# A change to a kernel

A Trainium2 kernel in Tile. Each change is traced through the code before it is run; then its result is given, and at the end why.

## The reference

~~~python
import numpy as np
import jax
import jax.numpy as jnp
def _softmax(x, axis=-1):
    return jax.nn.softmax(x, axis=axis)
def _gelu(x):
    return jax.nn.gelu(x, approximate=True)
def _silu(x):
    return jax.nn.silu(x)
def _sigmoid(x):
    return jax.nn.sigmoid(x)
def _layernorm(x, axis=-1, eps=1e-05):
    m = jnp.mean(x, axis=axis, keepdims=True)
    v = jnp.var(x, axis=axis, keepdims=True)
    return (x - m) / jnp.sqrt(v + eps)
def _scatter_add(tgt, idx, src, axis=0):
    return tgt.at[idx].add(src)
def _segment_sum(src, seg, n):
    return jax.ops.segment_sum(src, seg, n)
kernel_name = 'mk_cond_resid_d1_seqx_r4_8c6c49'
def setup_inputs(seed: int=0):
    np.random.seed(seed)
    _w = jnp.asarray
    def _rec_inputs():
        import jax
        import jax.numpy as jnp
        _rk = jax.random.key(seed)
        x = -0.0002928 + 1 * jax.random.normal(jax.random.fold_in(_rk, 1), (64, 64, 256), jnp.float32)
        _lenS = 64 - jax.random.randint(jax.random.fold_in(_rk, 7), (64,), 0, max(1, 64 // 4) + 1, jnp.int32)
        _lenS2 = 64 - jax.random.randint(jax.random.fold_in(_rk, 8), (64,), 0, max(1, 64 // 4) + 1, jnp.int32)
        cond_256 = -0.106481 + 1.03144 * jax.random.normal(jax.random.fold_in(_rk, 11), (64, 64), jnp.float32)
        return (x, cond_256)
    x, cond_256 = _rec_inputs()
    def _L0_cond_setup():
        import jax, jax.numpy as jnp
        import numpy as np
        TOP_K = 2
        EPS = 1e-06
        B, S, H, G, E, M = (2, 512, 256, 64, 8, 512)
        key = jax.random.key(seed)
        ks = jax.random.split(key, 16)
        s_h = 1.0 / np.sqrt(H)
        s_g = 1.0 / np.sqrt(G)
        s_m = 1.0 / np.sqrt(M)
        return {'x': jax.random.normal(ks[0], (B, S, H), jnp.float32), 'genre_embed': jax.random.normal(ks[1], (B, 1, G), jnp.float32), 'rms_w': jnp.ones((H,), jnp.float32), 'wg_W': jax.random.normal(ks[2], (H, E), jnp.float32) * s_h, 'wg_b': jnp.zeros((E,), jnp.float32), 'gg_W': jax.random.normal(ks[3], (G, E), jnp.float32) * s_g, 'gg_b': jnp.zeros((E,), jnp.float32), 'W1': jax.random.normal(ks[4], (E, H, M), jnp.float32) * s_h, 'b1': jnp.zeros((E, M), jnp.float32), 'W2': jax.random.normal(ks[5], (E, M, M), jnp.float32) * s_m, 'b2': jnp.zeros((E, M), jnp.float32), 'W3': jax.random.normal(ks[6], (E, M, H), jnp.float32) * s_m, 'b3': jnp.zeros((E, H), jnp.float32)}
    _L0_cond_all = _L0_cond_setup()
    _L0_cond_in = {k: v for k, v in _L0_cond_all.items() if k in ('rms_w', 'wg_W', 'wg_b', 'gg_W', 'gg_b', 'W1', 'b1', 'W2', 'b2', 'W3', 'b3')}
    del _L0_cond_all
    return {'x': x, 'cond_256': cond_256, 'L0_cond_rms_w': _L0_cond_in['rms_w'], 'L0_cond_wg_W': _L0_cond_in['wg_W'], 'L0_cond_wg_b': _L0_cond_in['wg_b'], 'L0_cond_gg_W': _L0_cond_in['gg_W'], 'L0_cond_gg_b': _L0_cond_in['gg_b'], 'L0_cond_W1': _L0_cond_in['W1'], 'L0_cond_b1': _L0_cond_in['b1'], 'L0_cond_W2': _L0_cond_in['W2'], 'L0_cond_b2': _L0_cond_in['b2'], 'L0_cond_W3': _L0_cond_in['W3'], 'L0_cond_b3': _L0_cond_in['b3']}
def reference(x, cond_256, L0_cond_rms_w, L0_cond_wg_W, L0_cond_wg_b, L0_cond_gg_W, L0_cond_gg_b, L0_cond_W1, L0_cond_b1, L0_cond_W2, L0_cond_b2, L0_cond_W3, L0_cond_b3):
    import jax
    import jax.numpy as jnp
    def _L0_cond_ref(x, genre_embed, rms_w, wg_W, wg_b, gg_W, gg_b, W1, b1, W2, b2, W3, b3):
        import jax, jax.numpy as jnp
        import numpy as np
        TOP_K = 2
        EPS = 1e-06
        E = W1.shape[0]
        var = jnp.mean(x * x, axis=-1, keepdims=True)
        xn = rms_w * (x * jax.lax.rsqrt(var + EPS))
        gate = xn @ wg_W + wg_b + (genre_embed @ gg_W + gg_b)
        gate_w = jax.nn.softmax(gate, axis=-1)
        topk_w, topk_i = jax.lax.top_k(gate_w, TOP_K)
        cw = jnp.sum(jax.nn.one_hot(topk_i, E, dtype=x.dtype) * topk_w[..., None], axis=-2)
        h1 = jax.nn.relu(jnp.einsum('bsh,ehm->bsem', x, W1) + b1)
        h2 = jax.nn.relu(jnp.einsum('bsem,emn->bsen', h1, W2) + b2)
        out_e = jnp.einsum('bsen,enh->bseh', h2, W3) + b3
        return jnp.einsum('bseh,bse->bsh', out_e, cw)
    x = x + _L0_cond_ref(x, cond_256[:, None, :], L0_cond_rms_w, L0_cond_wg_W, L0_cond_wg_b, L0_cond_gg_W, L0_cond_gg_b, L0_cond_W1, L0_cond_b1, L0_cond_W2, L0_cond_b2, L0_cond_W3, L0_cond_b3)
    return x
_drawn_inputs = setup_inputs
def setup_inputs(seed=0):
    import zlib
    import numpy as np
    out = dict(_drawn_inputs(seed))
    spreads = {'L0_cond_rms_w': (1.0, 0.2),
     'L0_cond_wg_b': (0.0, 0.1),
     'L0_cond_gg_b': (0.0, 0.1),
     'L0_cond_b1': (0.0, 0.32),
     'L0_cond_b2': (0.0, 0.1),
     'L0_cond_b3': (0.0, 0.1)}
    factors = {}
    for name, (base, spread) in spreads.items():
        noise = np.random.default_rng([zlib.crc32(name.encode()), seed]).standard_normal(out[name].shape)
        drawn = base * np.exp(spread * noise) if base else spread * noise
        out[name] = jnp.asarray(drawn.astype(out[name].dtype))
    for name, factor in factors.items():
        out[name] = (out[name] * factor).astype(out[name].dtype)
    return out
~~~

## The kernel

This version passes the check below. Parts that the changes do not touch are left out, as marked.

~~~python
from contextlib import ExitStack
import numpy as np
import concourse.bass as bass
import concourse.tile as tile
from concourse import mybir
from concourse.bass import ts
from concourse.masks import make_identity
from concourse._compat import with_exitstack
F32 = mybir.dt.float32
F16 = mybir.dt.float16
F32R = mybir.dt.float32r
I32 = mybir.dt.int32
# ... lines 13 to 17 left out
SHAPES = [
# ... lines 19 to 77 left out
):
    nc = tc.nc
    V = nc.vector
    P = 128
    B, S, H = x.shape
    G = cond.shape[1]
    E, _, M = W1.shape
    NT = B * S
    NI = NT // P
    TPB = 4
    NG = NI // TPB
    HC = H // P
    MC = M // P
    REP = P // B
    TOPK = 2
    NA = 8
    GA = NA // TPB
    NB = NI - NA
    BT = 128
    SQ = 32
    WQ = 8
    WT = BT // WQ
    WT2, WT4 = 2 * WT, 4 * WT
    NPAIR = NT * TOPK
    HALF = 2
    EXS = range(1, E, 3)
    SEL = slice(EXS.start, EXS.stop, EXS.step)
    FE = len(EXS)
    F = HALF * FE
# ... lines 107 to 109 left out
    NS = len(SHAPES)
    RING = 3
    SLOTS = 4
    GC = 16
# ... lines 114 to 120 left out
    const = ctx.enter_context(tc.tile_pool(name="const", bufs=1))
    wall = ctx.enter_context(tc.tile_pool(name="wall", bufs=1))
    psum = ctx.enter_context(tc.tile_pool(name="psum", bufs=1, space=bass.MemoryType.PSUM))
    PB = [psum.tile([P, 512], F32, tag=f"pb{k}", name=f"pb{k}") for k in range(8)]
    def buf(pool, shape, name, dt=F32):
        return pool.tile(shape, dt, tag=name, name=name)
    rings = {}
    def ring(pool, shape, tag, bufs, b, dt=F32):
        if tag not in rings:
            rings[tag] = [buf(pool, shape, f"{tag}_{k}", dt) for k in range(bufs)]
        return rings[tag][b % bufs]
    rwT = const.tile([P, HC], F32, name="rwT")
    wg_in = const.tile([P, HC, E], F32, name="wg_in")
    cond_sb = const.tile([B, G], F32, name="cond_sb")
    gg_sb = const.tile([G + 2, E], F32, name="gg_sb")
    b3_sb = const.tile([P, E, H], F32, name="b3_sb")
    w1r = [wall.tile([P, HC, M], F32, name=f"w1r{k}") for k in range(RING)]
    w2r = [wall.tile([P, MC, M], F32, name=f"w2r{k}") for k in range(RING)]
    w3r = [wall.tile([P, MC, H], F32, name=f"w3r{k}") for k in range(RING)]
    front = ExitStack()
    head = front.enter_context(tc.tile_pool(name="head", bufs=1, side="right", reuse_waits="tile"))
    xTh = head.tile([P, 4, TPB * P], F32, name="xTh")
# ... lines 143 to 149 stand in the diff
    make_identity(nc, ident)
    nc.gpsimd.dma_start(cond_sb, cond)
    nc.gpsimd.dma_start(gg_sb[G : G + 1, :], gg_b.unsqueeze(0))
    nc.gpsimd.dma_start(gg_sb[G + 1 : G + 2, :], wg_b.unsqueeze(0))
    one = const.tile([P, 1], F32, name="one")
    V.memset(one, 1.0)
    onesr, tri, ntri = (head.tile([P, P], F32R, name=a) for a in ("ones", "tri", "ntri"))
    V.tensor_copy(onesr, one.to_broadcast([P, P]))
# ... lines 158 to 161 left out
    neg = const.tile([P, 1], F32, name="neg")
    V.memset(neg, -1.0)
    nc.gpsimd.affine_select(
        out=ntri, in_=neg.to_broadcast([P, P]), pattern=[[1, P]], compare_op=ALU.is_ge, fill=0.0, base=0, channel_multiplier=-1
    )
    both = head.tile([P, P // 2], F32, name="both")
    nc.gpsimd.tensor_tensor(both, ident[:, 0 : P // 2], ident[:, P // 2 : P], ALU.add)
    fresh = head.tile([P, NB, E], F32, name="fresh")
    V.memset(fresh, 0.0)
    V.memset(fresh[:, :, 0:1], -BIG)
    iotx = head.tile([P, P, GC], F16, name="iotx")
    ohA = buf(head, [P, P, GC], "hotA", F16)
# ... lines 174 to 176 left out
    iot = const.tile([P, 1], F32, name="iot")
    nc.gpsimd.iota(iot, [[0, 1]], base=0, channel_multiplier=1, allow_small_or_imprecise_dtypes=True)
    eidx = const.tile([P, E], F32, name="eidx")
    nc.gpsimd.iota(eidx, [[1, E]], base=0, channel_multiplier=0, allow_small_or_imprecise_dtypes=True)
# ... lines 181 to 191 stand in the diff
    toka = const.tile([P, NA], F32, name="toka")
    nc.gpsimd.iota(toka, [[1, NA]], base=-OFFA, channel_multiplier=NI, allow_small_or_imprecise_dtypes=True)
    tokc = const.tile([P, NI], F32, name="tokc")
    nc.gpsimd.iota(tokc, [[1, NI]], base=1, channel_multiplier=NI, allow_small_or_imprecise_dtypes=True)
    tokv = const.tile([P, NI], F32, name="tokv")
    nc.gpsimd.tensor_scalar(tokv, tokc, float(NT // 2), float(-NT - 1), ALU.is_gt, ALU.mult)
    tok16 = const.tile([P, NI], F16, name="tok16")
    nc.gpsimd.tensor_tensor(tokv, tokv, tokc, ALU.add)
    nc.gpsimd.tensor_copy(tok16, tokv)
    nc.gpsimd.tensor_copy(tile16, tidx)
# ... lines 202 to 208 stand in the diff
        k = j % (NG - GA)
        nc.sync.dma_start(
            big[:, k : k + n], xr[:, j * TPB : (j + n) * TPB, :].rearrange("p (j k) h -> p j k h", j=n)
        )
    gx = head
    def t2(name, n, dt=F32):
        return buf(gx, [P, n], name, dt)
    def t3(name, n):
        return buf(gx, [P, n, E], name)
    def te(name, dt=F32):
        return buf(gx, [P, E], name, dt)
    cw8B = t3("cw8B", NI)
    warm, ggate = te("warm"), te("ggate")
    wg_sb = buf(gx, [P, HC, 32], "wg_sb")
    condT = buf(gx, [G + 2, B, REP], "condT")
    ss = t2("ss", NI)
    graw = t3("graw", NI)
    gTf = buf(wall, [P, SLOTS * H], "gTs")
    gTs = gTf[:, 0 : TPB * P]
    sqs = {"A": buf(gx, [P, H], "sqA", F16), "V": buf(gx, [P, H], "sqV", F16)}
    TB = [PB[k] for k in (0, 1, 2, 5, 4, 6)]
    def squares(i, eng):
        xi = xin[i // TPB][:, i % TPB, :]
        if eng == "A":
            nc.scalar.activation(sqs[eng], xi, AF.Square, accum_out=ss[:, i : i + 1])
        else:
            V.tensor_tensor_reduce(sqs[eng], xi, xi, 1.0, 0.0, ALU.mult, ALU.add, ss[:, i : i + 1])
# ... lines 236 to 251 left out
    def gates(c, bufs):
        for q, n in enumerate(bufs):
            nc.tensor.matmul(
# ... lines 255 to 258 left out
                stop=c == HC - 1,
            )
    def gates_2(bufs, bank):
        for q, ns in enumerate(bufs):
            for c, n in enumerate(ns):
                r = 32 * (2 * c + q)
                nc.tensor.matmul(bank[r : r + 32, :], lhsT=wg_sb[:, c, :], rhs=turned(n), start=True, stop=True)
    def upright_2(dst):
        gtp = dst[:, 0 : TPB * P // 2].rearrange("p (k r) -> p k r", k=TPB)
        for k in range(TPB):
            nc.tensor.matmul(gtp[:, k], lhsT=gTs[:, ts(k, P)], rhs=both, start=True, stop=True)
        return gtp.rearrange("p k (q e) -> p q k e", q=2)[:, :, :, 0:E]
    def upright():
        gtp = PB[7].rearrange("p (k r) -> p k r", k=TPB)
        for k in range(TPB):
            nc.tensor.transpose(gtp[:, k], gTs[:, ts(k, P)], ident)
        return gtp.rearrange("p k (q e) -> p q k e", q=TPB)[:, :, :, 0:E]
# ... lines 276 to 284 stand in the diff
            n = self.n
            self.t = {a: t2(f"{a}{z}", n) for a in ("var", "y", "t", "rstd", "den", "d2")}
            self.gate, self.w = t3(f"gate{z}", n), t3(f"w{z}", n)
            self.oh, self.pr = (buf(gx, [P, TOPK, n * E], f"{a}{z}") for a in ("oh", "pr"))
# ... lines 289 to 291 left out
            self.incr = buf(gx, [P, 1 + E * n], f"inc{z}", F32R)
            self.inc = self.incr.bitcast(F32)
            V.tensor_copy(self.incr[:, 0:1], fresh[:, 0, 1:2])
            self.off = PB[6 if z == "A" else 7][:, 448 : 448 + 2 * E + 1]
            self.adj, self.tot = self.off[:, 0:E], self.off[:, E : 2 * E + 1]
            self.cw8 = cw8B[:, i0:i1, :] if z == "B" else t3("cw8A", n)
            same = gTs[:, 0 : n * (E + 1)] if z == "B" else t2("same", n * (E + 1))
            self.same = same.rearrange("p (i e) -> p i e", i=n)
            if z == "A":
                V.memset(same, 0.0)
        def over_e(self, t):
            return t.unsqueeze(2).to_broadcast([P, self.n, E])
# ... lines 304 to 307 left out
        def norm(self, root, between=None):
# ... lines 309 to 323 left out
        def choose(self, raw):
            gate, left, rstd = self.gate, self.pr[:, 0], self.t["rstd"]
# ... lines 326 to 370 left out
        def pick(self, dst, es=slice(0, E)):
# ... lines 372 to 395 left out
    lo16A = t2("lo16A", GC, F16)
    mv1A = buf(gx, [P, GC, FE], "mv1A", F16)
    mvA = buf(gx, [P, GC, F], "mvA", F16)
    mvAh = mvA.rearrange("p g (e h) -> p g e h", h=HALF)
# ... lines 400 to 403 left out
    def load_weights(q, parts=(0, 1, 2)):
        e = EXS[q]
        for k in parts:
            dst, src = (
# ... lines 408 to 412 left out
    left = [NA + i for i in (0, 4, 5, 2, 3)] + list(range(NA + 8, NI - 3))
    late = list(range(NI - 3, NI))
    def some(n):
        for _ in range(n):
            squares(left.pop(0), "V")
    def first_part():
        rw2 = gTs[0:HC, 0:P]
# ... lines 420 to 422 left out
        nc.scalar.dma_start(rw2, rms_w.rearrange("(c p) -> c p", c=HC))
# ... lines 424 to 430 left out
        for k in range(3):
            V.memset(ring(run, [P, H], "xg", 3, k), 0.0)
        V.memset(cgR, 0.0)
# ... lines 434 to 443 stand in the diff
        turn_pe(0, 0, 0)
        nc.tensor.transpose(rwp, rw2, ident[:HC, :HC])
        V.tensor_copy(rwT, rwp)
        for c in range(HC):
            V.tensor_scalar(wg_sb[:, c, 0:E], wg_in[:, c, :], rwT[:, c : c + 1], None, ALU.mult)
        turn_copy(0, "V", 0)
        turn(0, 1, 1, "A", 1)
        turn(1, 0, 2, "V", 2)
        squares(TPB + 2, "A")
        turn(1, 1, 3, "A", 3)
        squares(TPB + 3, "A")
        squares(1, "A")
        nc.tensor.transpose(cps, cond_sb, ident[:B, :B])
        for i in (0, TPB, TPB + 1):
            squares(i, "V")
            if i == TPB:
                V.tensor_copy(condT[0:G], cps.unsqueeze(2).to_broadcast([G, B, REP]))
        for j in range(NG - GA, NG):
            load_x(j)
        nc.sync.dma_start(vecs[0 : E * MC, :], b1.rearrange("e (c p) -> (e c) p", p=P))
        nc.sync.dma_start(vecs[E * MC : 2 * E * MC, :], b2.rearrange("e (c p) -> (e c) p", p=P))
        load_weights(0, (0, 1))
        gates_2(((0, 1), (2, 3)), PB[3])
        nc.scalar.copy(gTs[:, 0 : 2 * P], PB[3][:, 0 : 2 * P])
        pA.norm(True, lambda: nc.scalar.copy(gTs[:, 2 * P :], PB[3][:, 2 * P :]))
        turn(GA, 0, 0, "A", 0)
# ... lines 470 to 472 left out
        chosen = pA.choose(upright_2(PB[4]))
        turn(GA + 1, 0, 1, "A", 1)
# ... lines 475 to 477 left out
        turn_pe(GA + 1, 1, 4)
        for q in (2, 3):
            turn(GA + q, 0, q, "A", q)
# ... lines 481 to 486 stand in the diff
            pA.ohe[:, :, SEL].rearrange("p k e i -> p k i e"),
            toka.unsqueeze(1).unsqueeze(3).to_broadcast([P, TOPK, NA, FE]),
            ALU.mult,
        )
# ... lines 491 to 496 stand in the diff
        for i in (6, 7):
            squares(NA + i, "A")
        V.scalar_tensor_tensor(
            pA.slot, pA.inc[:, 1:].rearrange("p (e i) -> p e i", e=E), -1.0 - MID, pA.along(pA.adj), ALU.add, ALU.add
# ... lines 501 to 509 stand in the diff
            hs = slice(g0, g0 + GH)
            V.tensor_tensor(
                ohA[:, :, hs], iotx[:, :, hs], lowA[:, hs].unsqueeze(1).to_broadcast([P, P, GH]), ALU.is_equal
            )
            for g in range(g0, g0 + GH):
                nc.tensor.matmul(tabA, lhsT=ohA[:, :, g], rhs=mvA[:, g, :], start=(g == 0), stop=(g == GC - 1))
        pA.totals()
        turn_copy(3, "A", 2)
        V.tensor_scalar(sa[:, 0:F], tabA, 0.0, float(NT), ALU.is_equal, ALU.mult)
        V.scalar_tensor_tensor(idxA, tabA, float(OFFA), sa[:, 0:F], ALU.add, ALU.add)
        V.tensor_copy(totA1, pA.tot)
    def other_loads():
        tick = nc.gpsimd.tensor_copy(t2("tick", 1), iot)
        load_weights(0, (2,))
        load_weights(1, (0,))
        tc.add_manual_dep(
            loads[2].ins,
            tick.ins.name,
            mybir.DependencyInfo(mybir.DependencyClass.Sync, mybir.DependencyReason.DATA),
            reason="the first tile's rows go first",
# ... lines 530 to 537 left out
    def second_part():
        for t in xgR:
            nc.gpsimd.memset(t[:, SLOTS - 1], 0.0)
        nc.gpsimd.tensor_copy(
            swap.rearrange("p (b k) -> p b k", k=NQ), ident.rearrange("p (k b) -> p b k", b=SQ)
        )
        j0 = GA + 4
        vps = PB[4][:, 384 : 384 + 2 * E * MC]
        pA.weights()
        some(1)
        nc.tensor.transpose(vps, vecs, ident[: 2 * E * MC, : 2 * E * MC])
        V.tensor_copy(vT.rearrange("p l e c -> p (l e c)"), vps)
        squares(NA + 1, "A")
        turn(j0, 0, 4, "A", 1)
        some(2)
        turn(j0 + 1, 0, 6, "A", 0)
        gates(1, range(4))
        nc.scalar.copy(gTs, PB[3])
        some(2)
        turn(j0, 1, 5, "V", 3)
        turn(j0 + 1, 1, 7, "V", 5)
        transpose_x(0)
# ... lines 560 to 571 stand in the diff
        )
    mms = []
    def table(n=TOPK * NI):
        while mms and mms[0][2] < n:
            lo, hi, g = mms.pop(0)
            nc.tensor.matmul(PB[7][:, 0:NREST], lhsT=lo, rhs=hi, start=(g == 0), stop=(g == TOPK * NI - 1))
    def token_numbers(half):
        cs = ts(half, NI // 2)
        nc.scalar.copy(tokw[:, cs], tok16[:, cs].unsqueeze(2).to_broadcast([P, NI // 2, NREST]))
    def rest():
        V.memset(pB.same[:, :, 0:1], 0.0)
        pB.norm(False)
        for _ in pB.choose(None):
            pass
        yield
        token_numbers(1)
        more, low = te("more"), buf(gx, [P, FE, NA], "low")
        V.tensor_tensor(more, totA1[:, 1:], totA1[:, 0:E], ALU.subtract)
        V.tensor_scalar(more[:, SEL], more[:, SEL], float(-HALF * BT), 0.0, ALU.add, ALU.max)
        V.tensor_scalar(
            low, pA.slot[:, SEL], HALF * BT - MID, float(-4 * NPAIR - HALF * BT), ALU.is_lt, ALU.mult
        )
        yield
        pB.ranks()
        pB.totals()
        mm, base, offs, nbf, top, key, rank, hf, sL = (
# ... lines 598 to 605 stand in the diff
            return t.unsqueeze(1).to_broadcast([P, E, E])
        def down(t):
            return t.unsqueeze(2).to_broadcast([P, E, E])
        V.tensor_tensor(mm, more, pB.tot[:, 1:], ALU.add)
        V.tensor_tensor(mm, mm, pB.tot[:, 0:E], ALU.subtract)
        V.tensor_scalar(nb_i, mm, float(BT - 1), None, ALU.add)
        V.scalar_tensor_tensor(key, mm, float(E), eidx, ALU.mult, ALU.subtract)
        V.tensor_scalar(nb_i, nb_i, BT.bit_length() - 1, None, ALU.arith_shift_right)
        V.tensor_tensor(cmp, across(key), down(key), ALU.is_gt)
        V.tensor_copy(nbf, nb_i)
        V.scalar_tensor_tensor(offs, pB.adj, -1.0, more, ALU.add, ALU.add)
        V.tensor_tensor(hot, cmp, across(nbf), ALU.mult)
        V.tensor_reduce(base, hot, AX.X, ALU.add)
        V.scalar_tensor_tensor(offs, base, float(BT), offs, ALU.mult, ALU.add)
        V.tensor_scalar(top, base, float(BT), MID, ALU.mult, ALU.add)
        V.tensor_tensor(pB.slot, pB.inc[:, 1:].rearrange("p (e i) -> p e i", e=E), pB.along(offs), ALU.add)
        V.tensor_tensor(pA.slot, pA.slot, pA.along(top), ALU.add)
        V.scalar_tensor_tensor(pA.slot[:, SEL], pA.slot[:, SEL], float(-HALF * BT), low, ALU.add, ALU.add)
# ... lines 624 to 639 left out
        for c in range(NCH):
            cols = slice(c * GC, (c + 1) * GC)
# ... lines 642 to 655 left out
            if c == 0:
# ... lines 657 to 662 left out
                for k in range(1, NCH):
                    his = hi16[:, k * GC : (k + 1) * GC]
                    nc.scalar.copy(wides[k], his.unsqueeze(2).to_broadcast([P, GC, NREST]))
# ... lines 666 to 671 left out
        table()
        V.tensor_scalar(sa, tab, 0.0, float(NT + 1), ALU.is_le, ALU.mult)
# ... lines 674 to 676 left out
        turned, idxf = PB[7][:, P : P + NREST], t2("idxf", NREST)
# ... lines 678 to 680 left out
        V.tensor_reduce(rank, cmp, AX.X, ALU.add)
        V.tensor_scalar(hf_i, hf_i, WQ.bit_length() - 1, None, ALU.arith_shift_right)
        V.tensor_tensor(hot, across(rank), down(eidx), ALU.is_equal)
# ... lines 684 to 690 stand in the diff
        V.scalar_tensor_tensor(okk, vm, 0.0, shp[:, :, 2 * E], ALU.is_equal, ALU.mult)
        V.tensor_tensor(viol, near, lower, ALU.is_le)
        V.tensor_reduce(vm, viol, AX.X, ALU.max)
        V.scalar_tensor_tensor(okk, vm, 0.0, okk, ALU.is_equal, ALU.mult)
        V.tensor_copy(idxG, turned)
        V.tensor_reduce(prio, okk, AX.X, ALU.max)
        V.tensor_scalar(nex, prio, -1.0, float(NS), ALU.mult, ALU.add)
        yield
    run = ctx.enter_context(tc.tile_pool(name="run", bufs=1))
    ww, ex, cgs = {}, {}, {}
    adds = []
    FIRST = [(0, 4), (4, 3)]
# ... lines 703 to 707 left out
    def shapes():
        head = [(b, n * WT, 0) for b, n in FIRST]
        at = FIRST[-1][0] + FIRST[-1][1]
        sure = -(-NSURE // E)
        for ws in SHAPES:
            arm, b0 = list(head), 0
            for r, w in enumerate(ws):
                n = -(-w // WT)
                b, some = b0, []
# ... lines 717 to 727 left out
    ARMS = list(shapes())
    plan = [(b, n * WT, 0) for b, n in FIRST] + [(FIRST[-1][0] + FIRST[-1][1], SLOTS * WT, 0)]
    def width(u):
        return BT if u < F else WQ * plan[u - F][1]
    def group(u):
        return u // HALF if u < F else F + plan[u - F][2]
    def follow(u):
        return u > F and group(u) == group(u - 1)
    def size(u):
        return (width(u) + BT - 1) // BT
    def paired(u):
        return size(u) > 1
    def tiles(u):
# ... lines 741 to 746 left out
    def slots(u):
        n = size(u)
        s0 = 0 if n > 2 else u * n % SLOTS
        return slice(s0, s0 + n)
    def index(b):
        return idxA[:, b : b + 1] if b < F else idxR[:, b - F : b - F + 1]
    def fetch(dst, src, b, at=None):
# ... lines 754 to 764 left out
    def gather(b):
        fetches.append(fetch(ring(run, [P, H], "xg", 3, b), xrows, b))
# ... lines 767 to 772 left out
    def gather_cw(u):
        for k, b in enumerate(tiles(u)):
            cg = cgs[b] = cgR[:, u % NCG, k]
            fetch(cg, (cwdA if b < F else cwdR)[:, :], b)
    xT = buf(run, [P, HC, SLOTS, BT], "xT")
# ... lines 778 to 791 left out
    def shuffle(u, j=None):
        h, s0 = half(u, j), slots(u).start
# ... lines 794 to 797 left out
    def transpose_x(u):
        bs, s0 = tiles(u), slots(u).start
        if u > F:
            q = slice(s0 * NQ, (s0 + size(u)) * NQ)
            V.transpose(
                xT.rearrange("p c s (k b) -> p (s k) c b", b=SQ)[:, q],
                shs.rearrange("p s k (a c) -> p (s k) c a", a=SQ)[:, q],
            )
            return
        tp = PB[4][:, 0 : HC * BT].rearrange("p (c t) -> p c t", c=HC)
        g = ring(run, [P, H], "xg", 3, bs[0]).rearrange("p (r c) -> p c r", c=HC)
        for c in range(HC):
            nc.tensor.transpose(tp[:, c], g[:, c], ident)
        nc.scalar.copy(xT[:, :, s0, :], tp)
    back = ExitStack()
    room = {}
    def turn_over():
        front.close()
        pool = ctx.enter_context(tc.tile_pool(name="late", bufs=1, side="right", reuse_waits="tile"))
        room["w2"] = [pool.tile([P, MC, M], F32R, name=f"w2{a}") for a in "hld"]
# ... lines 818 to 820 left out
    def expert(u, engine):
        b = tiles(u)[0]
        _, (e,) = nc.values_load_multi_w_load_instructions(
            ebt[b - F : b - F + 1, 0:1],
            engines=[engine],
            min_val=0,
            max_val=E - 1,
            skip_runtime_bounds_check_because="a count of E - 1 comparisons",
# ... lines 829 to 831 left out
    def stream_1(u, engine=mybir.EngineType.Activation):
        e = expert(u, engine)
        QUEUES[engine].dma_start(w1r[group(u) % RING], W1[e].rearrange("e (p c) m -> p (e c) m", c=HC))
    def stream_3(u, engine=mybir.EngineType.Activation):
        e = expert(u, engine)
        QUEUES[engine].dma_start(w3r[group(u) % RING], W3[e].rearrange("e (c p) h -> p (e c) h", p=P))
    def stream_2(u, engine=mybir.EngineType.Activation):
        e = expert(u, engine)
        QUEUES[engine].dma_start(w2r[group(u) % RING], W2[e].rearrange("e (c p) n -> p (e c) n", p=P))
# ... lines 841 to 847 left out
    def stage_1(u):
        if u < F:
            q = group(u)
            ww[u] = [w1r[q], vT[:, :, EXS[q], :], w2r[q], w3r[q]]
            return
        if follow(u):
            ex[u] = ex[u - 1]
            ww[u] = ww[u - 1][0:4]
            return
        e = ex[u] = expert(u, mybir.EngineType.DVE)
        bb = ring(run, [P, 2, MC], "bb", 3, group(u))
        V.tensor_copy(bb.unsqueeze(2), vT[:, :, e])
        k = group(u) % RING
        ww[u] = [w1r[k], bb, w2r[k], w3r[k]]
# ... lines 862 to 867 left out
    def scaled(u, eng="V"):
        for _ in scaling(u, eng):
            pass
    def scaling(u, eng):
        cws = []
        ww[u].append(cws)
        e = expert(u, mybir.EngineType.Activation) if eng == "A" and u >= F else ex.get(u)
        for k, b in enumerate(tiles(u)):
            cg = cgs.pop(b)
            bc = ring(run, [P, H], "bc", 4, turn_of(u, k))
            if u < F:
                e = EXS[group(u)]
# ... lines 880 to 882 left out
            if eng == "V":
                V.tensor_scalar(bc, b3e, cw, None, ALU.mult)
            else:
                nc.scalar.mul(bc, b3e, cw)
            cws.append((cw, bc))
# ... lines 888 to 917 stand in the diff
    def high_w(dst, src):
        nc.scalar.activation(dst[0], src, AF.Copy, scale=NEAR * FINE)
    def low_w(dst, src):
        V.scalar_tensor_tensor(dst[1], plain(dst[0]), -1.0 / FINE, src, ALU.mult, ALU.add)
    def span_w(dst):
        V.tensor_tensor(dst[2], plain(dst[0]), plain(dst[1]), ALU.subtract)
    def split_w(dst, src):
# ... lines 925 to 935 stand in the diff
        cs = slice(n * P, m * P)
        return [t[:, :, cs] for t in room["w2"]], ww[u][2][:, :, cs]
    def split_w2(u, n):
        split_w(*w2_of(u, n, n + 1))
    def xs_of(u, c=slice(0, HC)):
        return [t[:, c, 0 : width(u)] for t in xl]
    def cols_of(u):
        return xT[:, :, slots(u)].rearrange("p c s t -> p c (s t)")[:, :, 0 : width(u)]
    def high_rows(u):
        nc.scalar.activation(xs_of(u)[0], cols_of(u), AF.Copy, scale=NEAR)
    def low_rows(u):
        h, l, _ = xs_of(u)
        V.tensor_tensor(l, cols_of(u), plain(h), ALU.subtract)
    def span_rows(u):
        h, l, d = xs_of(u)
        V.scalar_tensor_tensor(d, plain(l), 1.0 / FINE, plain(h), ALU.mult, ALU.subtract)
# ... lines 952 to 958 left out
    def near(u, l, n):
        ws, xs = (w1l, xl) if l == 0 else (room["w2"], room["h1"])
        bank, k = PB[n][:, 0 : width(u)], HC if l == 0 else MC
# ... lines 962 to 971 left out
        nc.scalar.activation(bank, bank, AF.Identity, bias=ww[u][1][:, l, n : n + 1], scale=1.0 + 1.0 / FINE)
    def cross(u, l, n):
        ws, xs = (w1l, xl) if l == 0 else (room["w2"], room["h1"])
        bank, k = PB[n][:, 0 : width(u)], HC if l == 0 else MC
        for c in range(k):
            nc.tensor.matmul(
                bank,
                lhsT=ws[2][:, c, ts(n, P)],
# ... lines 980 to 984 left out
        if l == 0:
            nc.scalar.activation(hs_of(u, n)[0], bank, AF.Relu, scale=NEAR)
            lows(u, room["h1"], n)
        elif fine(u, ending[0]):
            nc.scalar.activation(room["h2"][0][:, n, 0 : width(u)], bank, AF.Relu, scale=NEAR)
            lows(u, room["h2"], n)
        else:
# ... lines 992 to 1010 stand in the diff
            return ring(run, [P, H], "xg", 3, u)
        if u in ends and k < 3:
            return ring(run, [P, H], "xg", 3, k)
        return ys[u % 2][:, slots(u).start + k]
    def sums(u, k):
        if u in ends:
            return PB[4 + k][:, 0:H]
        bank, part = (u % 2, 0) if size(u) == 1 else (k // 2, k % 2)
        return PB[5 + bank][:, ts(part, H)]
    def layer3(u, which=None, order=range(MC), part=range(MC)):
        w3 = ww[u][3]
        for k in which or range(size(u)):
            for i, n in enumerate(order):
                cols = within(u, k)
                if i in part:
                    nc.tensor.matmul(
                        sums(u, k)[0 : cols.stop - cols.start],
                        lhsT=native(u)[:, n, cols],
                        rhs=w3[:, n, :],
                        start=(i == 0),
                        stop=(i == MC - 1),
                    )
    def near3(u):
        for k in range(size(u)):
            cols = within(u, k)
# ... lines 1036 to 1045 left out
    def scale3(u):
        row = b3_sb[:, ex.pop(u)]
        for k in range(0, size(u), 2):
            n = min(2, size(u) - k)
            two = PB[5 + k // 2][:, 0 : n * H].rearrange("p (k h) -> p k h", k=n)
            V.scalar_tensor_tensor(two, two, 1.0 + 1.0 / FINE, row.to_broadcast([P, n, H]), ALU.mult, ALU.add)
    def cross3(u):
        for k in range(size(u)):
            cols = within(u, k)
            for n in range(MC):
                nc.tensor.matmul(
                    sums(u, k)[0 : cols.stop - cols.start],
                    lhsT=room["h2"][2][:, n, cols],
                    rhs=room["w3"][2][:, n, :],
                    start=False,
                    stop=n == MC - 1,
                    skip_group_check=True,
                )
        ww[u].append([(cgs.pop(b), None) for b in tiles(u)])
    def give(u, which=None):
# ... lines 1066 to 1072 stand in the diff
            cw, bc = cws[k]
            n = within(u, k).stop - k * BT
            y = y_of(u, k)
            if bc is None:
                nc.scalar.mul(y[0:n], sums(u, k)[0:n], cw[0:n])
            else:
                V.scalar_tensor_tensor(y[0:n], sums(u, k)[0:n], cw[0:n], bc[0:n], ALU.mult, ALU.add)
            given[u] += 1
            if F - 4 <= u < F:
                owed.append((b, y[0:n]))
            else:
                add_rows(b, y[0:n])
        if given[u] == len(bs):
            ww.pop(u)
    owed = []
    def pay():
        adds.append([])
        add_rows(*owed.pop(0))
    def add_rows(b, y):
        add = nc.gpsimd.indirect_dma_start(
            out=orows,
            out_offset=bass.IndirectOffsetOnAxis(ap=index(b)[0 : y.shape[0]], axis=0),
# ... lines 1095 to 1100 left out
        if b < F:
            for f in fills[1:]:
                tc.declare_no_dep(add.ins, f.ins, reason="the first F tiles hold tokens of the first part alone")
        behind = list(adds[-2]) if len(adds) > 1 else [fills[0]]
        if b >= F and not behind_fills:
# ... lines 1106 to 1112 stand in the diff
                a.ins.name,
                mybir.DependencyInfo(mybir.DependencyClass.Sync, mybir.DependencyReason.DATA),
                reason="a token's row is read and written back",
            )
        adds[-1].append(add)
    given = {}
# ... lines 1119 to 1170 stand in the diff
        for j in (0, 1):
# ... lines 1172 to 1186 stand in the diff
            gather_unit(u + 2)
            stow(u + 2)
        if u == F:
            gather_cw(F)
            pay()
        follows = u + 1 < last
        fresh_next = follows and not follow(u + 1)
        if follows:
            gather_cw(u + 1)
        if u == F + 1:
            pay()
        further = u > F and u + 3 < last
        if further:
            gather_unit(u + 3)
        n3, limbs = size(u - 1), fine(u - 1, last)
        fresh = u > F and not follow(u)
# ... lines 1203 to 1277 left out
        if u > F:
            near(u, 1, 2)
            near(u, 1, 3)
        for n in range(MC):
            cross(u, 1, n)
            if n == 1 and u == F:
                span_rows(u + 1)
            if n == 2 and hints:
                hints.pop()()
# ... lines 1287 to 1289 left out
    def close(u):
        ends.add(u)
        for k in range(size(u)):
            layer3(u, [k])
            give(u, [k])
# ... lines 1295 to 1303 stand in the diff
            if u == last - 2 and last - 1 > CUT:
                nc.gpsimd.drain()
    hints = []
    other = rest()
    def routing():
        next(other, None)
    CUT = F + 1
    ENGS = (
        mybir.EngineType.SP,
        mybir.EngineType.PE,
        mybir.EngineType.DVE,
        mybir.EngineType.Activation,
        mybir.EngineType.Pool,
    )
    ACT = mybir.EngineType.Activation
    with tc.manual_schedule():
        first_part()
        gather(0)
        other_loads()
        gather(1)
# ... lines 1324 to 1343 stand in the diff
    for k in tc.Switch(arm, len(ARMS), hint="tail"):
        for d, old in zip(kept, state):
            d.clear()
# ... lines 1347 to 1350 left out
        plan[:] = ARMS[k]
        last = F + len(plan)
        with tc.manual_schedule():
            steps(CUT, last + 1, last)
# ... lines 1355 to 1358 left out
_OUTS = [((64, 64, 256), "float32")]
def kernel(**inputs):
# ... lines 1361 to 1367 left out
    for name in _INS:
        a = _np.ascontiguousarray(inputs[name])
        arrays[f"in_{name}_dram"] = a
        args.append(nc.dram_tensor(f"in_{name}_dram", a.shape, _mybir.dt.from_np(a.dtype), kind="ExternalInput").ap())
    for i, (shape, dtype) in enumerate(_OUTS):
        dt = _mybir.dt.from_np(_np.dtype(dtype))
        args.append(nc.dram_tensor(f"out_{i}_dram", shape, dt, kind="ExternalOutput").ap())
# ... lines 1375 to 1379 left out
~~~

## The check

Each version is built for the chip and then run in the instruction-level simulator with its race detector on. The run must end, and the outputs must be finite and agree with the reference within bounds. A version can fail by a data race, a semaphore race, a deadlock, NaN or inf, wrong values, a read of memory that it has not written, or a refusal by the build. The simulator fills memory that was never written with NaN and refuses most reads of bytes that still belong to an earlier tile. Tile gives a tile its slot at its first write; tiles of one tag take their slots in the order in which the code first writes them, while other ready work may be reordered; a deadlock over slots is found when the kernel is built. The race detector takes semaphore waits and drains, with what follows from them, as order. Queue order serves between TensorE's matmuls and transposes, except in the row-tile case below; on another engine it does not order a compute instruction's write after an earlier compute instruction's read, whatever the distance. It also counts as data races, when nothing orders them, two engines on one PSUM bank and 32-partition quadrant, reads included; two matmuls from different row tiles of one tiling mode into one bank and quadrant; and two Pool instructions in which different Q7 cores both read or both write the same 16 partitions, the cores being counted from each operand's start partition. A wait on an engine's compute instruction covers its earlier compute instructions. Most reads of SBUF or PSUM bytes last written under another tensor's name are refused, padding included.

## Change 1, to the kernel above

~~~diff
--- before.py
+++ after.py
@@ -143,7 +143,7 @@
     big = head.tile([P, NG - GA, TPB, H], F32, name="big")
     vecs = head.tile([2 * E * MC, P], F32, name="vecs")
     bigf = big.rearrange("p j k h -> p (j k h)")
-    hid = [wall.tile([P, MC, BT], F32, name=f"hid{k}") for k in range(2)]
+    hid = [wall.tile([P, MC, HALF * BT], F32, name=f"hid{k}") for k in range(2)]
     w1l = [wall.tile([P, HC, M], F32R, name=f"w1{a}") for a in "hld"]
     xl = [wall.tile([P, HC, SLOTS * BT], F32R, name=f"x{a}") for a in "hld"]
     ident = const.tile([P, P], F32, name="ident")
@@ -181,11 +181,11 @@
     tidx = const.tile([P, NREST], F32, name="tidx")
     tile16 = const.tile([P, NREST], F16, name="tile16")
     nc.gpsimd.iota(tidx, [[1, NREST]], base=0, channel_multiplier=0, allow_small_or_imprecise_dtypes=True)
-    shp = head.tile([P, NS, 2 * E + 1], F32, name="shp")
+    shp = head.tile([1, NS, 2 * E + 1], F32, name="shp")
     known = [[*ws, *(w - (w - 1) % WT - 1 for w in ws), NS - k] for k, ws in enumerate(SHAPES)]
     nc.gpsimd.dma_start(
         shp,
-        nc.inline_tensor(np.array(known, np.float32), name="shapes").ap().unsqueeze(0).to_broadcast([P, NS, 2 * E + 1]),
+        nc.inline_tensor(np.array(known, np.float32), name="shapes").ap().unsqueeze(0),
     )
     OFFA = NT // 2 - 4
     assert OFFA % NI >= NA
@@ -202,7 +202,7 @@
     idxA = const.tile([P, F], I32, name="idxA")
     idxR, idxG = (const.tile([P, NREST], I32, name=f"idx{a}") for a in "RG")
     ebt = const.tile([P, 1], I32, name="ebt")
-    nex = const.tile([P, 1], I32, name="nex")
+    nex = const.tile([1, 1], I32, name="nex")
     vT = const.tile([P, 2, E, MC], F32, name="vT")
     xin = [big[:, j % (NG - GA)] for j in range(NG)]
     def load_x(j, n=1):
@@ -276,9 +276,9 @@
     def row_numbers(half):
         hs = ts(half, P // 2)
         nc.scalar.copy(iotx[:, hs], rows[:, hs].unsqueeze(2).to_broadcast([P, P // 2, GC]))
-    def busy(n):
+    def busy(n, bank=3):
         for _ in range(n):
-            nc.tensor.transpose(PB[3][:, 0:P], ident, ident)
+            nc.tensor.transpose(PB[bank][:, P : 2 * P], ident, ident)
     class Part:
         def __init__(self, z, i0, i1):
             self.i0, self.i1, self.n, self.z = i0, i1, i1 - i0, z
@@ -434,10 +434,9 @@
         V.tensor_scalar(iot16, iotr, 0.5, None, ALU.add)
         V.tensor_tensor(rows, iot16, iot16, ALU.mult)
         nc.gpsimd.dma_start(cwdA.rearrange("(p i) e -> p i e", p=P)[:, NA:NI, :], cw8B[:, NA:NI, :])
-        for n in (TPB, TPB, TPB, TPB, TPB, TPB, 2, 2, 2, 1, 1, 1):
+        for n in (TPB, TPB, TPB, TPB, TPB, TPB, 2, 1, 1, 1):
             dst = PB[3][:, 0 : n * P].rearrange("p (k c) -> p k c", k=n)
             nc.tensor.matmul(dst, lhsT=onesr, rhs=onesr.unsqueeze(1).to_broadcast([P, n, P]), start=True, stop=True)
-        busy(1)
         rwp, cps, gps = PB[7][:, P : P + HC], PB[6][0:G, 2 * P : 2 * P + B], PB[7][:, 3 * P : 3 * P + E]
         for i in (2, 3):
             squares(i, "A")
@@ -481,6 +480,7 @@
         turn_pe(GA + 2, 1, 1)
         for _ in chosen:
             pass
+        busy(3, 7)
         pA.ranks()
         V.tensor_tensor(
             mv1A.rearrange("p (k i) e -> p k i e", k=TOPK),
@@ -491,6 +491,7 @@
         pA.exps()
         gates(0, range(4))
         turn_pe(GA + 3, 1, 2)
+        busy(3, 7)
         turn_copy(0, "A", 0)
         turn_copy(1, "A", 4)
         turn_copy(2, "A", 1)
@@ -501,9 +502,10 @@
         )
         pA.pick(lo16A.rearrange("p (k i) -> p k i", k=TOPK), SEL)
         V.tensor_tensor(lowA, lo16A, lo16A, ALU.mult)
+        side = lo16A.unsqueeze(2).to_broadcast([P, GC, FE])
+        V.scalar_tensor_tensor(mvAh[:, :, :, 0], side, 0.0, mv1A, ALU.is_lt, ALU.mult)
         nc.gpsimd.tensor_scalar(second, lo16A, 0.0, None, ALU.is_gt)
         nc.gpsimd.tensor_tensor(mvAh[:, :, :, 1], mv1A, second.unsqueeze(2).to_broadcast([P, GC, FE]), ALU.mult)
-        nc.gpsimd.tensor_tensor(mvAh[:, :, :, 0], mv1A, mvAh[:, :, :, 1], ALU.subtract)
         tabA = PB[7][:, 0:F]
         GH = GC // 4
         for g0 in range(0, GC, GH):
@@ -560,12 +562,6 @@
         raw = upright()
         nc.scalar.copy(graw[:, NA : NA + 4 * TPB, :].rearrange("p (q k) e -> p q k e", q=4), raw)
         some(4)
-    def third_part():
-        some(len(left))
-        squares(late.pop(), "A")
-        gates_2(((4, 5), (6, 7)), PB[7])
-        nc.scalar.copy(gTs, PB[7])
-        squares(late.pop(), "A")
     def last_upright():
         nc.scalar.copy(
             graw[:, NA + 4 * TPB : NI, :].rearrange("p (q k) e -> p q k e", q=2), upright_2(PB[6])
@@ -598,8 +594,9 @@
             te(a) for a in ("mm", "base", "offs", "nbf", "top", "key", "rank", "hf", "sL")
         )
         nb_i, hf_i = te("nb_i", I32), te("hf_i", I32)
-        prio, turn_e = (t2(a, 1) for a in ("prio", "turn_e"))
-        vm, okk, viol = t2("vm", NS), t2("okk", NS), buf(gx, [P, NS, E], "viol")
+        turn_e = t2("turn_e", 1)
+        prio, vm, okk = (buf(gx, [1, n], a) for a, n in (("prio", 1), ("vm", NS), ("okk", NS)))
+        viol = buf(gx, [1, NS, E], "viol")
         cmp, hot = (buf(gx, [P, E, E], a) for a in ("cmp", "hot"))
         sl = buf(gx, [P, TOPK, NI], "sl")
         def across(t):
@@ -684,7 +681,7 @@
         V.tensor_copy(hf, hf_i)
         V.tensor_tensor(cmp, hot, across(hf), ALU.mult)
         V.tensor_reduce(sL, cmp, AX.X, ALU.add)
-        near = sL.unsqueeze(1).to_broadcast([P, NS, E])
+        near = sL[0:1].unsqueeze(1).to_broadcast([1, NS, E])
         upper, lower = (shp[:, :, k * E : k * E + E] for k in (0, 1))
         V.tensor_tensor(viol, near, upper, ALU.is_gt)
         V.tensor_reduce(vm, viol, AX.X, ALU.max)
@@ -888,30 +885,29 @@
             if k == size(u) - 1:
                 ex.pop(u, None)
             yield
-    def layer1(u, between=None):
+    def layer1(q):
+        u = HALF * q
         w1, bb = ww[u][0:2]
-        w = BT
-        cols = xT[:, :, slots(u), :].rearrange("p c s t -> p c (s t)")
+        s0 = slots(u).start
+        cols = xT[:, :, s0 : s0 + HALF, :].rearrange("p c s t -> p c (s t)")
         for m in range(MC):
-            ph = PB[m][:, 0:w]
+            ph = PB[m][:, 0 : HALF * BT]
             for c in range(HC):
                 nc.tensor.matmul(
                     ph, lhsT=w1[:, c, ts(m, P)], rhs=cols[:, c, :], start=(c == 0), stop=(c == HC - 1)
                 )
             nc.scalar.activation(hid[0][:, m], ph, AF.Relu, bias=bb[:, 0, m : m + 1])
-            if between and m in between:
-                between[m]()
-    def layer2(u, between=None):
-        _, bb, w2 = ww[u][0:3]
+    def layer2(q, between):
+        _, bb, w2 = ww[HALF * q][0:3]
         for n in range(MC):
-            ph = PB[n][:, 2 * BT : 3 * BT]
+            ph = PB[n][:, HALF * BT : 2 * HALF * BT]
             for m in range(MC):
                 nc.tensor.matmul(
                     ph, lhsT=w2[:, m, ts(n, P)], rhs=hid[0][:, m], start=(m == 0), stop=(m == MC - 1)
                 )
             nc.scalar.activation(hid[1][:, n], ph, AF.Relu, bias=bb[:, 1, n : n + 1])
-            if between and n in between:
-                between[n]()
+            for step in between.get(n, ()):
+                step()
     NEAR, FINE = 1.0 - 2.0**-13, 2.0**-12
     def plain(t):
         return t.bitcast(F32)
@@ -925,11 +921,6 @@
         high_w(dst, src)
         low_w(dst, src)
         span_w(dst)
-    def split_x(dst, src):
-        h, l, d = dst
-        nc.scalar.activation(h, src, AF.Copy, scale=NEAR)
-        V.tensor_tensor(l, src, plain(h), ALU.subtract)
-        V.scalar_tensor_tensor(d, plain(l), 1.0 / FINE, plain(h), ALU.mult, ALU.subtract)
     def split_w1(u, c):
         split_w([t[:, c] for t in w1l], ww[u][0][:, c])
     def w2_of(u, n, m):
@@ -992,19 +983,26 @@
             nc.scalar.activation(native(u)[:, n, 0 : width(u)], bank, AF.Relu)
     ending = [0]
     def native(u):
-        return hid[1] if size(u) == 1 else w2r[(group(u) + 1) % RING]
+        if size(u) > 1:
+            return w2r[(group(u) + 1) % RING]
+        k = u % HALF if u < F else 0
+        return hid[1][:, :, ts(k, BT)]
     def lows(u, t3, n):
         h, l = (t[:, n, 0 : width(u)] for t in t3[0:2])
         V.scalar_tensor_tensor(l, PB[n][:, 0 : width(u)], 0.0, plain(h), ALU.max, ALU.subtract)
     def transpose_part(u, j):
         some = range(size(u))[half(u, j)]
         cs = slice(some[0] * BT, (some[-1] + 1) * BT)
+        h, l, _ = (t[:, :, cs] for t in xl)
         for c in range(HC):
-            bank = (PB[4], PB[7])[c]
+            bank = ((PB[4], PB[7]), (PB[0], PB[1]))[j][c]
             for k in some:
                 g = xgR[u % 2][:, k].rearrange("p (r c) -> p c r", c=HC)
                 nc.tensor.transpose(bank[:, ts(k, P)], g[:, c], ident)
-            split_x([t[:, c, cs] for t in xl], bank[:, cs])
+            nc.scalar.activation(h[:, c], bank[:, cs], AF.Copy, scale=NEAR)
+            V.tensor_tensor(l[:, c], bank[:, cs], plain(h[:, c]), ALU.subtract)
+        if j:
+            span_rows(u)
     ys = [buf(run, [P, SLOTS, H], f"ys{a}") for a in "EO"]
     def y_of(u, k):
         if F - 3 <= u < F:
@@ -1066,7 +1064,7 @@
         bs, cws = tiles(u), ww[u][4]
         if u not in given:
             given[u] = 0
-            if not F - 4 <= u < F:
+            if not F - 4 <= u < F and not follow(u):
                 adds.append([])
         for k in which or range(size(u)):
             b = bs[k]
@@ -1106,7 +1104,7 @@
             behind += fills[1:]
             behind_fills.append(b)
         for a in adds[-1]:
-            tc.declare_no_dep(add.ins, a.ins, reason="the tiles of a unit are of one expert: no token twice")
+            tc.declare_no_dep(add.ins, a.ins, reason="the tiles are of one expert: no token twice")
         for a in behind:
             tc.add_manual_dep(
                 add.ins,
@@ -1119,52 +1117,62 @@
     ends = set()
     behind_fills = []
     NF = 4
-    def head_step(u, more):
-        if u + 3 < F:
-            gather(u + 3)
-        for k in range(3 * u, min(3 * u + 3, F)):
-            gather_cw(k)
-        layer1(u)
-        if u == 0:
-            third_part()
-            layer2(u, {0: lambda: squares(late.pop(), "A"), 1: last_upright, 2: lambda: transpose_x(1)})
-            token_numbers(0)
-            stage_1(1)
-            more()
-            return
-        if u == F - 2:
-            table()
-            more()
-        transpose_x(u + 1)
-        stage_1(u + 1)
-        scaled(u - 1, "A")
-        layer3(u - 1)
-        if u == F - 2:
-            more()
-            pay()
-            stage_1(F)
-            for c in range(HC):
-                split_w1(F, c)
-            give(u - 1)
-            layer2(u)
-            return
-        if u < F - 2:
-            more()
-        give(u - 1)
-        layer2(u, {1: {2: more}, 2: {3: more}, 3: {0: lambda: table(2 * GC)}}.get(u))
-        if u == F - 3:
-            stream_1(F, mybir.EngineType.SP)
-            stream_2(F, mybir.EngineType.SP)
-            stream_3(F, mybir.EngineType.SP)
     def fill(k):
         i = NA + k * (NB // NF)
         f = nc.sync.dma_start(our[:, i : i + NB // NF, :], xr[:, i : i + NB // NF, :])
         for a in sum(adds, []):
             tc.declare_no_dep(f.ins, a.ins, reason="the first F tiles hold tokens of the first part alone")
         fills.append(f)
-    def bridge():
-        u = F - 1
-        layer1(u)
+    def singles(more):
+        def turn_x(u):
+            return lambda: transpose_x(u)
+        for u in range(F):
+            stage_1(u)
+        gather(3)
+        for u in range(3):
+            gather_cw(u)
+        some(len(left))
+        gates_2(((4, 5), (6, 7)), PB[7])
+        transpose_x(1)
+        gather(4)
+        for u in range(3, F):
+            gather_cw(u)
+        nc.scalar.copy(gTs, PB[7])
+        for i in late:
+            squares(i, "A")
+        layer1(0)
+        last_upright()
+        layer2(0, {2: [turn_x(2)], 3: [turn_x(3)]})
+        token_numbers(0)
+        more()
+        gather(5)
+        layer1(1)
+        more()
+        more()
+        for u in (0, 1):
+            scaled(u, "A")
+            layer3(u)
+        more()
+        for u in (0, 1):
+            give(u)
+        layer2(1, {0: [more], 2: [turn_x(4)], 3: [turn_x(5), more]})
+        stream_1(F, mybir.EngineType.SP)
+        stream_2(F, mybir.EngineType.SP)
+        stream_3(F, mybir.EngineType.SP)
+        layer1(2)
+        table(2 * GC)
+        scaled(2, "A")
+        scaled(3, "A")
+        layer3(2)
+        more()
+        layer3(3)
+        more()
+        stage_1(F)
+        for c in range(HC):
+            split_w1(F, c)
+        for u in (2, 3):
+            give(u)
+        pay()
         turn_over()
         gather_unit(F + 1)
         pay()
@@ -1172,15 +1180,18 @@
             stow(F + 1, j)
         for j in (0, 1):
             shuffle(F + 1, j)
-        scaled(u - 1, "A")
-        layer3(u - 1)
-        give(u - 1)
-        def among(n):
-            if n < 2:
-                transpose_part(F, n)
-            else:
-                split_w2(F, n - 2)
-        layer2(u, {n: lambda n=n: among(n) for n in range(MC)})
+        layer2(
+            2,
+            {
+                0: [lambda: split_w2(F, 0)],
+                1: [lambda: split_w2(F, 1)],
+                2: [lambda: transpose_part(F, 0)],
+                3: [lambda: transpose_part(F, 1)],
+            },
+        )
+        scaled(4, "A")
+        layer3(4)
+        give(4)
     def row(u, last):
         streams(u, last)
         if u <= F + 1:
@@ -1295,9 +1306,7 @@
     def steps(u0, u1, last):
         ending[0] = last
         for u in range(u0, u1):
-            if u == F - 1:
-                bridge()
-            elif u < last:
+            if u < last:
                 row(u, last)
             else:
                 close(u - 1)
@@ -1324,20 +1333,16 @@
         second_part()
         pA.spread(cwdA, pA.cw8, 0)
         gather(2)
-        stage_1(0)
-        for u in range(F - 1):
-            head_step(u, routing)
-        for u in range(F - 1, CUT):
-            if u == F:
-                _, (arm,) = nc.values_load_multi_w_load_instructions(
-                    nex[0:1, 0:1],
-                    min_val=0,
-                    max_val=len(ARMS) - 1,
-                    skip_runtime_bounds_check_because="the number of a shape of the tail",
-                )
-                tc.switch_hint({e: arm for e in ENGS if e != ACT}, len(ARMS), "tail")
-                hints.append(lambda: tc.switch_hint({ACT: arm}, len(ARMS), "tail"))
-            steps(u, u + 1, F + len(plan))
+        singles(routing)
+        _, (arm,) = nc.values_load_multi_w_load_instructions(
+            nex[0:1, 0:1],
+            min_val=0,
+            max_val=len(ARMS) - 1,
+            skip_runtime_bounds_check_because="the number of a shape of the tail",
+        )
+        tc.switch_hint({e: arm for e in ENGS if e != ACT}, len(ARMS), "tail")
+        hints.append(lambda: tc.switch_hint({ACT: arm}, len(ARMS), "tail"))
+        steps(F, CUT, F + len(plan))
     kept = (ww, ex, cgs, given)
     state = [{k: list(v) if isinstance(v, list) else v for k, v in d.items()} for d in kept]
     done, due = [list(a) for a in adds], list(owed)
~~~

### Trace

1. Hunks in order.
- `hid`: two tiles [P, 4, 256], previously 128 wide.
- `shp`, `nex`, `prio`, `vm`, `okk`, `viol`: one partition instead of 128.
- `busy(n, bank)`: columns 128:256 of a chosen bank; two `busy(3, 7)` calls added, `busy(1)` and two warm-up matmuls removed.
- `mvAh[..., 0]`: VectorE compare-and-multiply replaces the Pool subtraction.
- `third_part` folded into `singles`.
- `near` now reads `sL[0:1]`.
- `layer1(q)`, `layer2(q)`: two tiles per pass, PB[0..3].
- `split_x` dropped; `native` picks a half of `hid[1]`; `transpose_part` uses PB[4], PB[7], PB[0], PB[1].
- `give`: no new `adds` list when `follow(u)`.
- `head_step` and `bridge` replaced by `singles`; `steps` and the driver adjusted.

2. Space. `hid` goes from 2 to 4 KiB per tile, 4 KiB more per partition in `wall`. The one-partition tiles keep their free bytes. `head`, `late` and `run` contents are partly left out, so a total cannot be formed. Visible `wall` is 12+24+12+8+12+12+4 = 84 KiB. This stays a modest risk.

3. One-partition operands. The DMA source is `unsqueeze(0)`, shape [1, NS, 17], matching `shp`. `viol` [1, NS, 8], `near` [1, NS, 8], `upper` and `lower` agree, `vm` and `okk` are [1, NS], and `nex` takes `prio` [1, 1]. The load reads `nex[0:1, 0:1]`, exactly the written bytes. No partition above 0 is named in any printed reader.

4. `busy(3, 7)`. It writes PB[7][:, 128:256] with identity transposes. Does it break an open group there? The Trainium skill's PSUM page says a start clears the whole bank's bits for its quadrants. `pA.off` is in PB[6]; the `tabA` group in PB[7] opens later, in the g loop, after both calls. `rwp` and `gps` were used earlier in the code, and Tile orders engines on one bank. The later `turned` matmul rewrites its columns before they are read. The insides of `ranks` and `exps` are left out.

5. `mvAh[..., 0]`. Old value: `mv1A` minus `mv1A * (lo16A > 0)`, that is `mv1A` where lo16A <= 0. New: `mv1A` where lo16A < 0. Does zero differ? `iot16` and the slots are half-offset, so a real pick is nonzero. A pair outside SEL sums to zero, but its `ohe` is zero on SEL, so `mv1A` is zero too, and the product is 0 both ways. `side` and `mv1A` are both [P, 16, 3]; both SBUF inputs start in partition 0. Pool writes the other interleaved column, disjoint bytes, and both writers precede the matmuls under tracked dependencies.

6. Slots of `xT`. `slots(u)` for u = 0..5 starts at 0, 1, 2, 3, 0, 1. layer1(0) reads 0:2, layer1(1) 2:4, layer1(2) (u = 4) 0:2. Tiles 0 and 1 are turned before layer1(0); 2 and 3 inside layer2(0); 4 and 5 inside layer2(1), after layer1(0) has read slots 0 and 1. Each read follows its write.

7. Ring `xg`, three buffers. gather(3) reuses buffer 0 after `transpose_x(0)` in `second_part`; gather(4) follows transpose_x(1); gather(5) follows layer2(0), which holds transpose_x(2). Outputs y of u = 3, 4, 5 go to buffers 0, 1, 2 after transposes 3, 4, 5. No data is lost.

8. `hid` and PSUM. layer1 uses PB[m][:, 0:256], layer2 PB[n][:, 256:512]; each group runs start to stop without another start in its bank. `hid[1]` of pair 0 is read by layer3(0) and layer3(1) before layer2(1) writes it; pair 1 by layer3(2), (3) before layer2(2). layer3(4) reads half 0; u = 5 reads half 1, since 5 % 2 = 1. Sums go to PB[5] and PB[6]; give(0), give(1) read them before layer3(2), (3) overwrite. `hid[0]` is rewritten by layer1(1) after layer2(0). Shapes are 256 on both sides.

9. `transpose_part(F, 1)`. Size is 4, so the second half is columns 256:512 of PB[0] and PB[1]. Does this hit layer2(2) results? It is called after n = 3, and the ReLUs of n = 0 and 1 have been issued as readers of those columns; the transposes are later in the code and Tile makes them wait. `h`, `l` cover both halves and both c, then `span_rows(F)` writes all 512 columns of `d`, after both parts. `d` is therefore whole before `cross(F, 0, n)`.

10. Routing count. Old: 1 + 2 + 2 + 1 = 6 steps of `more` before the three streams, then 2. New: after layer2(0) one; after layer1(1) two; after layer3(0), (1) one; in layer2(1) two: 6 before the streams, then 2 after. Total 8 both ways, so `ebt` and `nex` are as far along as before. The explicit full `table()` disappears; is the group left unfinished? `rest` itself calls `table()` before reading `tab`, and `mms` hands out each matmul once, in order. The accumulation ends with g = 63. Late squares and `last_upright` come before the first `more`, as `pB.norm` and `pB.choose` need.

11. Weights. `stream_1(F)`, `stream_2(F)`, `stream_3(F)` write ring entry 6 % 3 = 0, after layer1(0), layer2(0) and layer3(0), (1). `stage_1(u)` for all six only records views. `scaled` appends at index 4, which `give` reads. The old code already fetched all six `cg` rows before the first `scaled` of tile 3, so the earlier fetch fits `cgR`.

12. Adds. Lists: give(0), give(1) open their own; tiles 2 to 5 are owed and paid by four calls (two in `singles`, row F, row F+1). At each pay an entry exists: 2 and 3 before the first two, 4 before row F, 5 given in row F. give(F) comes in row F+1 after its pay, then give(F+1) joins the same list. Is a token twice in it? `follow` requires the same group, and `stage_1` reuses that expert's index, so rows are distinct. `behind` is `adds[-2]`, the last paid tile; the next expert waits on the whole merged list. Waits for `fills` come with the first add of b >= F, ahead on the Pool queue.

13. Release. `turn_over` closes `head` after the eighth `more`; later code uses `idxR`, `nex`, `ebt`, `hid`, which lie in `const` or `wall`. `room` exists before `split_w2`.

14. Forecast. The riskiest new access is the transposes into PB[0] and PB[1] columns 256:512; the ReLU reads issued first, which Tile makes them wait for, close it. The merged add list closes on one expert per group. What remains is the unsummed space and left-out lines. A pass is expected.

Verdict before the run: it passes the check (chance of passing: 80 in 100).

### Result

The version passed the check.

## Why change 1 passed

A near version gave wrong values:

~~~text
output 0 (64, 64, 256): relative error 3.401e-02 (under 2e-2 is asked for); farthest at (36, 39, 87): -0.15365652740001678 for -1.7979460954666138
~~~

From that version to this one:

~~~diff
--- before.py
+++ after.py
@@ -1132,10 +1132,10 @@
         for u in range(3):
             gather_cw(u)
+        some(len(left))
+        gates_2(((4, 5), (6, 7)), PB[7])
+        transpose_x(1)
         gather(4)
         for u in range(3, F):
             gather_cw(u)
-        some(len(left))
-        gates_2(((4, 5), (6, 7)), PB[7])
-        transpose_x(1)
         nc.scalar.copy(gTs, PB[7])
         for i in late:
~~~

The most breakable spot is the three-buffer ring "xg". `ring` returns `rings[tag][b % bufs]`, so tiles 1 and 4 share buffer 1 (4 % 3 = 1). In `singles`, `transpose_x(1)` stands before `gather(4)`. It reads tile 1's rows from that buffer into `xT` before `gather(4)` replaces them, and Tile makes the gather wait for those reads. The other reuses keep the same order: `gather(3)` follows `transpose_x(0)` of `second_part`, and `gather(5)` follows `layer2(0, {2: [turn_x(2)], ...})`.

The near version issued `gather(4)` first. No reader of tile 1's rows then stood between `gather(1)` and `gather(4)`, so `transpose_x(1)`, later in the code, was ordered after `gather(4)` and turned tile 4's rows. Tile 1's expert output was computed from the wrong tokens and added to tile 1's rows. All of it is ordered, written and finite, and the buffer is one tile under one name. So no race, NaN or refusal arises, only the reported relative error of 3.401e-02. That tile 1 causes the farthest element is likely; the message names no tile.

The deciding rule comes from the code: a reader sees the last write before it in code order, and the ring holds three tiles.

On a chip. No chip run of this version is shown, and a pass in the simulator leaves that open.

The trace in hindsight. The forecast was right. Step 7 decided it: it names the ring of three buffers and says that "gather(4) follows transpose_x(1)", which is exactly the order the near version reversed. Recounted and correct: the 84 KiB of visible `wall` tiles, `slots` 0, 1, 2, 3, 0, 1, and the eight `more` calls, six of them before the streams. Step 4 rested on left-out parts of `ranks` and `exps`, step 5 on the left-out body of `pick`, step 11 on the old code's fetch order, since `NCG` is not printed, and step 12 on the unprinted middle of `row`. The pass settles for the simulator that space suffices, that the strict comparison in `mvAh[:, :, :, 0]` gives acceptable values on these inputs, and that the merged add list raises no race.

To carry over. When gathers into a ring of buffers are reordered, compute the index modulo the ring's length and check that the last read of the buffer's previous tile stands before the new gather in the code; Tile orders the accesses but keeps whatever data order the code states.
